# A change to a kernel

A Trainium2 kernel in Tile. Each change is traced through the code before it is run; then its result is given, and at the end why.

## The inputs

From the reference program:

~~~python
kernel_name = 'mk_adj_resnorm_d4_adj_256_2de995'
~~~

The reference program's inputs, by name, type and shape:

~~~text
x: float32 [3327, 256]
adj: int32 [3327, 3327]
L0_gnn_W_src_w: float32 [256, 256]
L0_gnn_W_src_b: float32 [256]
L0_gnn_W_tgt_w: float32 [256, 256]
L0_gnn_W_tgt_b: float32 [256]
L0_gnn_a_w: float32 [256]
L1_gnn_W: float32 [256, 256]
L1_gnn_a: float32 [512]
L2_gnn_W_fc: float32 [256, 256]
L2_gnn_b_fc: float32 [256]
L2_gnn_w_att: float32 [512]
L2_gnn_b_att: float32 []
L3_gnn_t: float32 []
L3_gnn_W1: float32 [4, 256, 64]
L3_gnn_a1: float32 [4, 128]
L3_gnn_W2: float32 [4, 256, 64]
L3_gnn_a2: float32 [4, 128]
~~~

## The kernel

This version passes the check below. Parts that the changes do not touch are left out, as marked.

~~~python
from contextlib import ExitStack
import concourse.bass as bass
import concourse.tile as tile
from concourse import mybir
from concourse.masks import make_identity
from concourse._compat import with_exitstack
F32 = mybir.dt.float32
BF16 = mybir.dt.bfloat16
I32 = mybir.dt.int32
U32 = mybir.dt.uint32
U16 = mybir.dt.uint16
AF = mybir.ActivationFunctionType
ALU = mybir.AluOpType
AX = mybir.AxisListType
PSUM = bass.MemoryType.PSUM
DRAM = bass.MemoryType.DRAM
P = 128
BANK = 512
SLOPE = 0.2
EPS = 1e-5
BIG = 1e30
KMAX = 56
FIRST = 3
BASE = 4096
SETS = (4, 7, 9, 6)
LEVELS = {
    4: (56, 37, 33, 29),
    6: (56, 39, 35, 33, 30, 27),
    7: (56, 39, 36, 34, 32, 29, 27),
    9: (56, 40, 37, 35, 33, 32, 30, 28, 26),
}
FAR = 1e6
ROW = 260
# ... lines 34 to 39 stand in the diff
    tc: tile.TileContext,
    x: bass.AP,
    x_t: bass.AP,
    adj: bass.AP,
    adj_t: bass.AP,
    w_src_t: bass.AP,
    b_src: bass.AP,
    w_tgt_t: bass.AP,
    b_tgt: bass.AP,
    a_w: bass.AP,
    l1_w_t: bass.AP,
    l1_a: bass.AP,
    l2_w: bass.AP,
    l2_b: bass.AP,
    l2_att: bass.AP,
    l2_batt: bass.AP,
    l3_w1: bass.AP,
    l3_a1: bass.AP,
    l3_w2: bass.AP,
    l3_a2: bass.AP,
    out: bass.AP,
):
    nc = tc.nc
    n, dim = x.shape
    nt = -(-n // P)
    kc = dim // P
    heads = l3_w1.shape[0]
    hd = l3_w1.shape[2]
    assert dim == kc * P and heads * hd == dim
    def rows_of(it):
        return min(P, n - it * P)
    ctx.enter_context(nc.allow_non_contiguous_dma(reason="biases as columns, weights by heads"))
    const = ctx.enter_context(tc.tile_pool(name="const", bufs=1))
    nodes = ctx.enter_context(tc.tile_pool(name="nodes", bufs=1))
    small = ctx.enter_context(tc.tile_pool(name="small", bufs=4))
    dram = ctx.enter_context(tc.tile_pool(name="dram", bufs=1, space=DRAM))
    ident = const.tile([P, P], F32, name="ident")
    make_identity(nc, ident)
    minus_half = const.tile([P, 1], F32, name="minus_half")
    nc.vector.memset(minus_half, -0.5)
    h = [nodes.tile([P, dim], F32, name=f"h{it}") for it in range(nt)]
    at_d = dram.tile([nt * P, n], BF16, name="at_d")
    assert n <= BASE
    table_d = dram.tile([n + 1, ROW], F32, name="table_d")
    EARLY = sum(SETS[:-1])
    w1 = const.tile([P, kc, dim + 2], F32, name="w1")
    feats_d = dram.tile([EARLY * P, dim + 2], F32, name="feats_d")
    rate1_d, *rate3_d = [
        [
            dram.tile([nh * (nt // 4 + (b < nt % 4)), P], F32, name=f"rate{x}{b}_d")
# ... lines 90 to 103 left out
    def load_row(work, src, name, tag=None):
        size = src.shape[0]
        if tag is None:
            t = work.tile([P, size], F32, tag="row_" + name, name=name, bufs=1)
        else:
            t = work.tile([P, size], F32, tag=tag, name=name, bufs=4)
        nc.sync.dma_start(
            t, bass.AP(tensor=src.tensor, offset=src.offset, ap=[[0, P], [1, size]])
# ... lines 112 to 117 left out
    def dots(work, dst, weight, row, nh):
        for c in range(kc):
            t = work.tile([P, dim], F32, tag="spread", name="dots", bufs=4)
            nc.vector.tensor_mul(t, weight[:, c, :dim], row)
            nc.vector.tensor_reduce(
                dst[:, c, :], t.rearrange("p (h d) -> p h d", h=nh), axis=AX.X, op=ALU.add
            )
    def attend(it, prob, proj, pool, psum, acc, col, width, copies):
        pn = rows_of(it)
        for g, j0 in enumerate(range(0, nt, 4)):
# ... lines 128 to 137 left out
            if whole < len(js):
                parts.append((rows_of(js[-1]), whole, whole + 1))
            for w, lo, hi in parts:
                if copies[g % len(copies)] == "v":
                    nc.vector.tensor_copy(pt[:w, lo:hi, :pn], ptp[:w, lo:hi, :pn])
                else:
                    nc.scalar.copy(pt[:w, lo:hi, :pn], ptp[:w, lo:hi, :pn])
# ... lines 145 to 185 left out
        for s, it in enumerate(block):
# ... lines 187 to 200 left out
        for s, it in enumerate(block):
# ... lines 202 to 209 left out
    def sparse0(lost):
        GROUP, TURNS, LEAD, SPREAD = 4, 22, 8, 8
        starts = [sum(SETS[:s]) for s in range(len(SETS))]
        with ExitStack() as s0:
            const0 = s0.enter_context(tc.tile_pool(name="s_const", bufs=1))
            io0 = s0.enter_context(tc.tile_pool(name="s_io", bufs=2))
            gath = s0.enter_context(tc.tile_pool(name="gath", bufs=1))
            ps0 = s0.enter_context(tc.tile_pool(name="s_ps", bufs=2, space=PSUM))
# ... lines 218 to 238 left out
            for c in range(kc):
                t = io0.tile([P, dim], F32, tag="minus", name="dots0")
                nc.vector.tensor_mul(t, w_tgt[:, c, :dim], a_row)
                nc.vector.tensor_reduce(w_tgt[:, c, dim : dim + 1], t, axis=AX.X, op=ALU.add)
# ... lines 243 to 249 left out
            nc.scalar.copy(a_ps[:, dim : dim + 1], ones[:, :1])
# ... lines 251 to 256 left out
            code = const0.tile([65, BANK], BF16, name="code")
            nc.vector.memset(code, 0.0)
            nc.vector.memset(code[64:65, :], 1.0)
            for row, pattern in ((0, [[16, BANK // 16], [0, 16]]), (32, [[0, BANK // 16], [1, 16]])):
                digit = io0.tile([P, PIECE], I32, tag="adj_i", name="digit", bufs=3)
                nc.gpsimd.iota(digit[:33, :BANK], pattern=pattern, base=0, channel_multiplier=0)
                nc.vector.tensor_copy(code[row : row + 1, :], digit[row : row + 1, :BANK])
            leads = const0.tile([65, len(banks_n), P], BF16, name="leads")
            nc.vector.memset(leads, 1.0)
            for b, (lo, _) in enumerate(banks_n):
                nc.vector.memset(leads[64:65, b, :], float(lo))
            upto = const0.tile([P, P], F32, name="upto")
            digit = io0.tile([P, PIECE], I32, tag="adj_i", name="digit", bufs=3)
            nc.gpsimd.iota(digit[:, :P], pattern=[[1, P]], base=0, channel_multiplier=0)
            nc.vector.tensor_copy(upto, digit[:, :P])
            own_i = const0.tile([P, nt], U32, name="own_i")
            for s, size in enumerate(SETS):
                nc.gpsimd.iota(
                    own_i[:, starts[s] : starts[s] + size], pattern=[[P, size]], base=0,
                    channel_multiplier=1,
                )
            marks = const0.tile([P, nt, 2], F32, name="own_marks")
            nc.vector.tensor_copy(marks[:, :, 0], own_i)
            minus_own = const0.tile([P, nt], F32, name="minus_own")
            nc.vector.tensor_scalar_mul(minus_own, own_i, -1.0)
            diag_i = const0.tile([P, nt], I32, name="diag_i")
            nc.vector.memset(diag_i, 0)
            for lo, hi in ((0, n // P), (n // P, nt)):
                if lo < hi:
                    nc.scalar.dma_start(
                        diag_i[: min(P, n - lo * P), lo:hi],
                        bass.AP(
                            tensor=adj.tensor, offset=adj.offset + lo * P * (n + 1),
                            ap=[[n + 1, min(P, n - lo * P)], [P * (n + 1), hi - lo]],
                        ),
                    )
            nc.vector.tensor_copy(marks[:, :, 1], diag_i)
            counts = const0.tile([P, nt, len(pieces) + 2], F32, name="counts")
            nc.vector.memset(counts, 0.0)
            nc.vector.tensor_scalar(
                counts[:, :, len(pieces)], marks[:, :, 1], -1.0, -float(KMAX),
                op0=ALU.mult, op1=ALU.add,
            )
            x_t_p = x_t.rearrange("(c p) n -> p c n", p=P)
# ... lines 301 to 307 stand in the diff
                s = max(s for s in range(len(SETS)) if starts[s] <= it)
                at0 = (it - starts[s]) * P
                return own_d[s][at0 : at0 + P, :]
            def columns_of(it):
                pn = rows_of(it)
                xt = io0.tile([P, kc, P], F32, tag="xt", name="xt", bufs=4)
                nc.sync.dma_start(xt[:, :, :pn], x_t_p[:, :, it * P : it * P + pn])
                return xt, pn
            def project(p, xt, pn, weight, bias=None):
                for k in range(kc):
                    nc.tensor.matmul(
                        p[:pn, : weight.shape[2]], xt[:, k, :pn], weight[:, k, :],
                        start=(k == 0), stop=(k == kc - 1 and bias is None),
                    )
                if bias is not None:
                    nc.tensor.matmul(
                        p[:pn, : weight.shape[2]], ones[:1, :pn], bias, start=False, stop=True
                    )
            def targets(it):
                xt, pn = columns_of(it)
                row = io0.tile([P, ROW], F32, tag="row", name="row", bufs=3)
                if pn < P:
                    nc.vector.memset(row, 0.0)
                pt = ps0.tile([P, BANK], F32, tag="acc", name="pt")
                project(pt, xt, pn, w_tgt, bt_row)
# ... lines 333 to 339 stand in the diff
                yield
                pss = ps0.tile([P, BANK], F32, tag="v", name="pss", bufs=3)
                project(pss, xt, pn, w_src, bs_row)
                yield
                minus = io0.tile([P, dim + 1], F32, tag="minus", name="minus")
                if pn < P:
                    nc.vector.memset(minus, 0.0)
                    nc.scalar.dma_start(own_rows(it)[pn:, AT_X : AT_X + dim], minus[pn:, :dim])
                nc.scalar.mul(minus[:pn], pss[:pn, : dim + 1], -1.0)
# ... lines 349 to 355 stand in the diff
                dram.tile([size * P, dim], F32, name=f"sums{s}_d") for s, size in enumerate(SETS)
            ]
            def chunks_of(w):
                if w == BANK:
                    half = BANK // 2
                    return [
                        lambda v, lo=lo: v.rearrange("p (x i) -> p x i", x=2)[
                            :, :, lo : min(half, lo + 52)
                        ]
                        for lo in range(0, half, 52)
                    ]
                count = -(-w // 104)
                ends = [w * c // count for c in range(count + 1)]
                return [lambda v, lo=lo, hi=hi: v[:, lo:hi] for lo, hi in zip(ends, ends[1:])]
            chunks = [chunks_of(hi - lo) for lo, hi in banks_n]
            len_c = sum(map(len, chunks))
            placed = {}
            listed = {}
            def steps_of(s):
                return SETS[s] * (len(banks_n) + 2) + 8
            def neighbours(s):
                size = SETS[s]
                keys = io0.tile([P, max(SETS)], F32, tag="keys", name="keys")
                ranks = io0.tile([P, max(SETS)], F32, tag="ranks", name="ranks")
                ranks_i = io0.tile([P, max(SETS)], U32, tag="ranks_i", name="ranks_i")
                key_rows = io0.tile([P, max(SETS) * P], F32, tag="key_rows", name="key_rows", bufs=1)
                payloads, loaded, cast, filled, cands, founds = [], {}, {}, {}, {}, {}
                of_rows = {}
                all_pieces = [(t, p) for t in range(size) for p in range(len(pieces))]
                units = [(t, b) for t in range(size) for b in range(len(banks_n))]
                def load(t, p):
                    lo, hi = pieces[p]
                    it, pn = starts[s] + t, rows_of(starts[s] + t)
                    adj_i = loaded[t, p] = io0.tile(
                        [P, PIECE], I32, tag="adj_i", name="adj_i", bufs=3
                    )
                    copy_rows(
                        nc.sync, adj_i[:pn, : hi - lo], adj[it * P : it * P + pn, lo:hi]
                    )
                def convert(t, p):
                    lo, hi = pieces[p]
                    it, pn = starts[s] + t, rows_of(starts[s] + t)
                    adj_b = cast[t, p] = io0.tile(
                        [P, PIECE], BF16, tag="adj_b", name="adj_b", bufs=3
                    )
                    if pn < P:
                        nc.vector.memset(adj_b, 0.0)
                    nc.scalar.activation(
                        adj_b[:pn, : hi - lo], loaded.pop((t, p))[:pn, : hi - lo], AF.Copy,
                        accum_out=counts[:pn, it, p : p + 1],
                    )
                def fill(t, b):
                    lo, hi = banks_n[b]
                    w, at0 = hi - lo, lo % PIECE
                    adj_b = cast[t, lo // PIECE]
                    v = filled[t, b] = ps0.tile([P, BANK], F32, tag="v", name="v", bufs=3)
                    nc.tensor.matmul(v[:, :w], leads[:, b, :], code[:, :w], start=True, stop=False)
                    own0 = (starts[s] + t) * P
                    own = lo <= own0 < hi
                    nc.tensor.matmul(
                        v[:, :w], raised, adj_b[:, at0 : at0 + w], start=False, stop=not own
                    )
                    if own:
                        wo = min(P, hi - own0)
                        nc.tensor.matmul(
                            v[:, own0 - lo : own0 - lo + wo], raised, minus_one[:, :wo],
                            start=False, stop=True,
                        )
                def scan(t, b):
                    if b == 0:
                        cands[t] = io0.tile([P, 8 + 8 * len_c], F32, tag="cand", name="cand")
                    spread = cands[t][:, 8:].rearrange("p (f c) -> p c f", f=8)
                    v, w = filled.pop((t, b)), banks_n[b][1] - banks_n[b][0]
                    c0 = sum(map(len, chunks[:b]))
                    for c, view in enumerate(chunks[b]):
                        nc.vector.max(spread[:, c0 + c, :], view(v[:, :w]))
                def sort(t):
                    cand = cands.pop(t)
                    few = cand[:, : 8 + FIRST * len_c]
                    nc.vector.max(cand[:, :8], cand[:, 8 + FIRST * len_c :])
                    found = founds[t] = io0.tile([P, KMAX], F32, tag="found", name="found")
                    for r in range(0, KMAX, 8):
                        nc.vector.max(found[:, r : r + 8], few)
                        if r + 8 < KMAX:
                            nc.vector.match_replace(
                                out=few, in_to_replace=found[:, r : r + 8], in_values=few,
                                imm_value=0.0,
                            )
# ... lines 444 to 450 stand in the diff
                    )
                    nc.scalar.copy(payload[:, KMAX:], marks[:, it, :])
                    payloads.append(payload)
                    junk = io0.tile([P, KMAX], F32, tag="junk_f", name="junk")
                    missing = counts[:, it, len(pieces) + 1 :]
                    nc.vector.tensor_scalar(
# ... lines 457 to 462 stand in the diff
                        keys[:, t : t + 1], counts[:, it, len(pieces) + 1 :], AF.Identity,
                        bias=minus_own[:, it : it + 1], scale=-4096.0,
                    )
                    key_diag = io0.tile([P, P], F32, tag="key_diag", name="key_diag")
                    nc.scalar.activation(key_diag, ident, AF.Copy, scale=keys[:, t : t + 1])
                    return key_diag
                def spread_key(t, key_diag):
                    row = ps0.tile([P, BANK], F32, tag="v", name="key_row", bufs=3)
                    nc.tensor.matmul(row[:, :P], ones, key_diag, start=True, stop=True)
                    return row
                def keep_key(t, row):
                    nc.scalar.copy(key_rows[:, t * P : (t + 1) * P], row[:, :P])
                turning = {}
                def turn_key(t, stage):
                    if t < 0 or t >= size:
                        return
                    if stage == 0:
                        turning[t] = key(t)
                    elif stage == 1:
                        turning[t] = spread_key(t, turning[t])
                    else:
                        keep_key(t, turning.pop(t))
                for k in all_pieces[:3]:
                    load(*k)
                convert(*all_pieces[0])
                for g in range(-2, len(units)):
                    if g + 2 < len(units):
                        t, b = units[g + 2]
                        if b % 2 == 0:
                            at = all_pieces.index((t, b // 2))
                            if at + 1 < len(all_pieces):
                                convert(*all_pieces[at + 1])
                            if at + 3 < len(all_pieces):
                                load(*all_pieces[at + 3])
                        fill(t, b)
                    if g >= 0:
                        t, b = units[g]
                        scan(t, b)
                        if b == 0:
                            of_rows[t] = sources(starts[s] + t)
                            next(of_rows[t])
                        if b in (3, 5):
                            next(of_rows[t])
# ... lines 506 to 513 left out
                for stage in range(3):
                    yield
                    turn_key(size - 1, stage)
                yield
                yield
                for t in range(size):
                    junk = io0.tile([P, max(SETS) * P], U16, tag="junk_r", name="junk2", bufs=1)
                    nc.vector.tensor_scalar(
                        junk[:, : size * P], key_rows[:, : size * P], keys[:, t : t + 1], 0.0,
                        op0=ALU.is_gt, op1=ALU.add, accum_out=ranks[:, t : t + 1],
                    )
                nc.vector.tensor_copy(ranks_i[:, :size], ranks[:, :size])
                placed[s] = ranks_i, payloads
                if s == 0:
                    permute(size, ranks, ranks_i, payloads)
                yield
            def permute(size, ranks, ranks_i, payloads):
                at = io0.tile([P, 2, max(SETS)], F32, tag="places", name="places", bufs=1)
                tile_i, tile_f, row_f = ranks_i[:, :size], at[:, 0, :size], at[:, 1, :size]
                nc.vector.tensor_scalar(
                    tile_i, tile_i, 7, None, op0=ALU.logical_shift_right
                )
                nc.vector.tensor_copy(tile_f, tile_i)
                nc.vector.scalar_tensor_tensor(
                    row_f, tile_f, -float(P), ranks[:, :size], op0=ALU.mult, op1=ALU.add
                )
                cols = size * (KMAX + 2)
                assert cols <= BANK and n >= P
                sorted_ps = ps0.tile([P, BANK], F32, tag="v", name="sorted", bufs=3)
                for t in range(size):
                    unit = io0.tile([P, P], F32, tag="key_diag", name="unit")
                    nc.vector.tensor_scalar(
                        unit, upto, row_f[:, t : t + 1], None, op0=ALU.is_equal
                    )
                    pick = io0.tile([P, max(SETS)], F32, tag="keys", name="pick")
                    nc.vector.tensor_scalar(
                        pick[:, :size], upto[:, :size], tile_f[:, t : t + 1], None, op0=ALU.is_equal
                    )
                    moving = io0.tile(
                        [P, size, KMAX + 2], F32, tag="moving", name="moving"
                    )
                    nc.vector.tensor_tensor(
                        moving, payloads[t][:, None, :].to_broadcast([P, size, KMAX + 2]),
                        pick[:, :size, None].to_broadcast([P, size, KMAX + 2]), op=ALU.mult,
                    )
                    nc.tensor.matmul(
                        sorted_ps[:, :cols], unit, moving.rearrange("p t k -> p (t k)"),
                        start=(t == 0), stop=(t == size - 1),
                    )
                lst = io0.tile([P, max(SETS), KMAX + 2], U32, tag="lst", name="lst")
                nc.vector.tensor_copy(
# ... lines 565 to 583 stand in the diff
                nc.vector.tensor_scalar(
                    pen[:, : SETS[s]], listed[s][:, : SETS[s], KMAX + 1], 0.0, -FAR,
                    op0=ALU.is_equal, op1=ALU.mult,
                )
            tiles = [(s, t) for s, size in enumerate(SETS) for t in range(size)]
            places = {key: LEVELS[SETS[key[0]]][key[1]] for key in tiles}
            def cuts_of(kt):
                ends = list(range(0, kt, GROUP)) + [kt]
                if kt % GROUP == 1:
                    ends[-2] -= 1
                return list(zip(ends, ends[1:]))
            parts = [(key, k0, k1) for key in tiles for k0, k1 in cuts_of(places[key])]
            SHIFT = (12 - len(parts)) % TURNS
            held = {}
            between = []
# ... lines 599 to 605 stand in the diff
                )
            def gather(q):
                (s, t), k0, k1 = parts[q]
                if (s, t) not in held:
                    gather_own(s, t)
                entry = held[s, t]
                g = gath.tile([P, GROUP, ROW], F32, tag=f"g{(q + SHIFT) % TURNS}", name="g")
                for k in range(k0, k1):
                    nc.gpsimd.indirect_dma_start(
                        out=g[:, k - k0, :], out_offset=None, in_=table_d[:, :],
                        in_offset=bass.IndirectOffsetOnAxis(
                            ap=entry["lst"][:, k : k + 1], axis=0
                        ),
                    )
                    if k % 2 and between:
                        between.pop(0)()
                entry["g"][k0] = g
            def lay_out(s, t):
                entry, kt = held[s, t], places[s, t]
                minus = entry["minus"] = ps0.tile([P, BANK], F32, tag="minus", name="minus_ps")
                nc.scalar.copy(minus[:, : dim + 1], entry["own"][:, : dim + 1])
                if kt < KMAX:
                    at = nt + starts[s] + t
                    nc.scalar.copy(lost[:, at : at + 1], entry["lst"][:, kt : kt + 1])
            def largest(y, rows, minus_src, m):
                nc.vector.tensor_tensor(
                    y, rows, minus_src[:, None, :].to_broadcast([P, m, dim + 1]), op=ALU.max
                )
            def weighted(y, sc):
                nc.vector.scalar_tensor_tensor(
                    y, y, 1.0, a_ps[:, : dim + 1], op0=ALU.mult, op1=ALU.mult, accum_out=sc
                )
            def score(q):
                (s, t), k0, k1 = parts[q]
                entry, kt, m = held[s, t], places[s, t], k1 - k0
                own, g, minus_src = entry["own"], entry["g"][k0], entry["minus"][:, : dim + 1]
                if k0 == 0:
                    entry["sc"] = io0.tile([P, KMAX + 1], F32, tag="sc", name="sc", bufs=3)
                    y_own = io0.tile([P, 1, dim + 1], F32, tag="y_own", name="y_own", bufs=1)
                    largest(y_own, own[:, None, AT_TGT : AT_TGT + dim + 1], minus_src, 1)
                sc = entry["sc"]
                y = io0.tile([P, GROUP, dim + 1], F32, tag="y0", name="y0")
                largest(y[:, :m, :], g[:, :m, : dim + 1], minus_src, m)
                if k0 == 0:
# ... lines 650 to 656 left out
            def weights(s, t):
                entry = held[s, t]
                kt, sc = places[s, t], entry["sc"]
                top = io0.tile([P, 1], F32, tag="top", name="top")
                nc.vector.tensor_reduce(
                    top, sc[:, : kt + 1], axis=AX.X, op=ALU.max, negate=True
                )
                total = entry["total"] = io0.tile([P, 1], F32, tag="total", name="total", bufs=3)
                w = entry["w"] = io0.tile([P, KMAX + 1], F32, tag="w0", name="w0", bufs=3)
# ... lines 666 to 668 left out
            def combine(s, t, i):
                entry = held[s, t]
                kt, w = places[s, t], entry["w"]
                k0, k1 = cuts_of(kt)[i]
                g = entry["g"][k0]
# ... lines 674 to 677 left out
                if i == 0:
                    entry["acc"] = ps0.tile([P, 2, dim], F32, tag="acc", name="acc0")
                    own_row = entry["own"][:, AT_TGT : AT_TGT + dim]
# ... lines 681 to 683 left out
                acc, m = entry["acc"], k1 - k0
# ... lines 685 to 694 left out
            def add_input(s, t):
                entry = held[s, t]
                inv = io0.tile([P, 1], F32, tag="inv0", name="inv0")
                nc.vector.reciprocal(inv, entry["total"])
                y = entry["y"] = io0.tile([P, dim], F32, tag="hs", name="hs")
                nc.vector.scalar_tensor_tensor(
                    y, entry["acc"][:, 0, :], inv, entry["own"][:, AT_X : AT_X + dim],
                    op0=ALU.mult, op1=ALU.add,
                )
                nc.vector.scalar_tensor_tensor(
                    y, entry["acc"][:, 1, :], inv, y, op0=ALU.mult, op1=ALU.add
                )
            def put_back(s, t):
                entry = held.pop((s, t))
                nc.gpsimd.indirect_dma_start(
                    out=sums_d[s][:, :],
                    out_offset=bass.IndirectOffsetOnAxis(
                        ap=entry["lst"][:, KMAX : KMAX + 1], axis=0
                    ),
                    in_=entry["y"][:, :], in_offset=None,
# ... lines 715 to 721 left out
            def finish_sums(s):
                for _ in settle(s):
                    pass
            def settle(s):
# ... lines 726 to 737 left out
                size = SETS[s]
                nc.vector.tensor_scalar(rstd[:, :size], mv[:, :size, 1], EPS, None, op0=ALU.add)
# ... lines 740 to 757 left out
            def load_next():
                nc.sync.dma_start(w1[:, :, :dim], l1_w_t.rearrange("(c p) f -> p c f", p=P))
                for v in (l1_a[dim:], l1_a[:dim]):
                    t = io0.tile([P, dim], F32, tag="minus", name="row1")
                    nc.sync.dma_start(
                        t, bass.AP(tensor=v.tensor, offset=v.offset, ap=[[0, P], [1, dim]])
                    )
                    rows1.append(t)
            def early_bank():
                return ps0.tile([P, BANK], F32, tag="v", name="early", bufs=3)
            def dots_next(x):
                for c in range(kc):
                    t = io0.tile([P, dim], F32, tag="hs", name="dots1")
                    nc.vector.tensor_mul(t, w1[:, c, :dim], rows1[x])
                    nc.vector.tensor_reduce(
                        w1[:, c, dim + x : dim + x + 1], t, axis=AX.X, op=ALU.add
                    )
            def turn_next(it):
# ... lines 776 to 781 left out
                nc.scalar.copy(ht, bank[:, : kc * P].rearrange("p (k i) -> p k i", k=kc))
            def project_next(it):
                ht, p = turned1.pop(it), early_bank()[:, : dim + 2]
                project(p, ht, P, w1)
                f = io0.tile([P, ROW], F32, tag="row", name="feat1", bufs=3)
                last = p[:, dim : dim + 1]
                nc.scalar.activation(f[:, dim : dim + 1], last, AF.Exp)
                nc.scalar.activation(f[:, dim + 1 : dim + 2], last, AF.Exp, scale=SLOPE - 1.0)
                nc.scalar.activation(
                    columns1[:, it : it + 1], p[:, dim + 1 :], AF.Exp, scale=1.0 - SLOPE
                )
                nc.scalar.activation(f[:, :dim], p[:, :dim], AF.Copy, scale=f[:, dim : dim + 1])
                at0 = it * P
                nc.sync.dma_start(feats_d[at0 : at0 + P, :], f[:, : dim + 2])
                for b, block in enumerate(blocks):
                    if it == block[-1]:
                        m, t = early_bank()[:, :P], len(block)
                        nc.tensor.matmul(
                            m[:t], columns1[:, block[0] : block[0] + t], ident, start=True,
                            stop=True,
                        )
                        row = io0.tile([P, P], F32, tag="key_diag", name="rate_rows1")
                        nc.scalar.copy(row[:t], m[:t])
                        nc.sync.dma_start(rate1_d[b][:, :], row[:t])
            none = io0.tile([1, ROW], F32, tag="row", name="none", bufs=3)
            nc.vector.memset(none, 0.0)
            nc.vector.memset(none[:, dim : dim + 1], -FAR)
            nc.scalar.dma_start(table_d[0:1, :], none)
            first = neighbours(0)
            for it in range(nt):
                for _ in targets(it):
                    pass
                next(first, None)
                next(first, None)
            for _ in first:
                pass
            ends, begins = {}, {}
            for q, (key, k0, k1) in enumerate(parts):
                if k1 == places[key]:
                    ends[q] = key
                if k0 == 0 and key[1] == 0:
                    begins[key[0]] = q
            due = {}
            def at_step(q, what, *args):
                due.setdefault(q, []).append(lambda: what(*args))
            def once_placed(q, what, *args):
                due_gathers.setdefault(q, []).append(lambda: what(*args))
            due_gathers = {}
            for q, (key, k0, _) in enumerate(parts):
# ... lines 831 to 839 stand in the diff
                for i in range(count):
                    at_step(q + 1 + i * SPREAD // max(count, SPREAD), combine, *key, i)
                at_step(q + 10, add_input, *key)
                at_step(q + 13, between.append, lambda key=key: put_back(*key))
                if key[1] == SETS[key[0]] - 1 and key[0] < len(SETS) - 1:
                    at_step(q + 21, take, key[0])
                    at_step(q + 27, finish_sums, key[0])
                    at_step(q + 33, finish_root, key[0])
                    at_step(q + 37, finish, key[0])
            at = begins[len(SETS) - 1]
            at_step(at - 12, load_next)
            at_step(at - 6, dots_next, 0)
            at_step(at - 4, dots_next, 1)
            for s in range(len(SETS) - 1):
                for it in range(starts[s], starts[s] + SETS[s]):
                    at_step(at, turn_next, it)
                    at_step(at + 2, project_next, it)
                    at += 2
                if s == len(SETS) - 3:
                    at = max(at, begins[len(SETS) - 1] + 38)
            for s in range(1, len(SETS)):
                lo, hi = starts[s] * P, min(n, (starts[s] + SETS[s]) * P)
                copy_rows(nc.sync, own_d[s][: hi - lo, AT_X : AT_X + dim], x[lo:hi, :])
# ... lines 863 to 871 stand in the diff
                owed[at] = steps
            for q in range(LEAD):
                gather(q)
            done = 0
            for q in range(len(parts)):
                left = [(d, c) for d, c in owed.items() if d >= q]
                goal = max((-(-(c - done) // (d - q + 1)) for d, c in left), default=0)
                for _ in range(goal):
                    while next(ahead[0], ahead) is ahead:
                        ahead.pop(0)
                    done += 1
                for what in due.pop(q, []):
                    what()
                if q + LEAD < len(parts):
                    for what in due_gathers.pop(q + LEAD, []):
                        what()
                    gather(q + LEAD)
                score(q)
                if q in ends:
                    weights(*ends[q])
            for q in sorted(due):
                for what in due[q]:
                    what()
                while between:
                    between.pop(0)()
            assert not between
            nc.vector.tensor_reduce(lost[:, :nt], counts, axis=AX.X, op=ALU.add)
            def last_group():
                s = len(SETS) - 1
                take(s)
                for _ in range(4):
                    yield
                yield from settle(s)
                finish_root(s)
                yield
                for lo in range(0, SETS[s], 6):
                    finish(s, lo, lo + 6)
                    yield
            return last_group()
    def dense0():
        with ExitStack() as l0:
            work = l0.enter_context(tc.tile_pool(name="work0", bufs=2))
            proj0 = l0.enter_context(tc.tile_pool(name="proj0", bufs=1))
# ... lines 915 to 917 left out
            io0 = l0.enter_context(tc.tile_pool(name="io0", bufs=2))
            relus = l0.enter_context(tc.tile_pool(name="relus", bufs=8))
            ps_sc = l0.enter_context(tc.tile_pool(name="ps_sc", bufs=2, space=PSUM))
            ps0 = l0.enter_context(tc.tile_pool(name="ps0", bufs=1, space=PSUM))
# ... lines 922 to 973 left out
            def finish0(it, z):
# ... lines 975 to 978 left out
                nc.vector.tensor_reduce(top[:pn], z[:pn], axis=AX.X, op=ALU.max, negate=True)
# ... lines 980 to 987 left out
            for it in range(nt):
# ... lines 989 to 1008 left out
                for lo, hi in zip(cuts, cuts[1:]):
# ... lines 1010 to 1030 left out
                    for q in range(G):
                        groups = [g for g in range(P // G) if g * G + q < pn]
                        for c in range(kc):
                            rs = []
                            for g in groups:
# ... lines 1036 to 1048 left out
                                rs.append(r)
# ... lines 1050 to 1064 left out
                for _ in pending:
                    pass
                pending = finish0(it, z)
            for _ in pending:
                pass
    def layers(rs, early=0, rest=None):
        work = rs.enter_context(tc.tile_pool(name="work", bufs=2))
        feats = rs.enter_context(tc.tile_pool(name="feats", bufs=1))
        rates = rs.enter_context(tc.tile_pool(name="rates", bufs=1))
        edges = rs.enter_context(tc.tile_pool(name="edges", bufs=3))
# ... lines 1075 to 1083 left out
        class Layer:
# ... lines 1085 to 1100 left out
            def project(self, j, ht, banks):
# ... lines 1102 to 1110 left out
                if self.leaky:
# ... lines 1112 to 1122 left out
                    size, at0 = len(blocks[b]), j - blocks[b][0]
# ... lines 1124 to 1129 left out
                    nc.scalar.activation(
                        self.columns[:, : nh * size].rearrange("p (h s) -> p h s", h=nh)[
# ... lines 1132 to 1135 left out
                else:
# ... lines 1137 to 1141 left out
                    for s in range(3):
                        nc.scalar.copy(f[:pn, s, : dim + 1], v[:pn])
# ... lines 1144 to 1146 left out
            def send_rates(self, b, banks):
                m, t = misc(banks), self.nh * len(blocks[b])
                nc.tensor.matmul(m[:t, :P], self.columns[:, :t], ident, start=True, stop=True)
                row = work.tile([P, P], F32, tag="spread", name="rate_rows", bufs=4)
                nc.scalar.copy(row[:t], m[:t, :P])
                nc.gpsimd.dma_start(self.rate_d[b][:, :], row[:t])
# ... lines 1153 to 1162 left out
            def weigh(self, j, b, at, h_of):
# ... lines 1164 to 1167 left out
                nc.vector.scalar_tensor_tensor(
                    e[:pn, : c1 - c0], self.rate[b][:pn, h_of, : c1 - c0], q,
                    at[:pn, : c1 - c0], op0=ALU.max, op1=ALU.mult,
                )
                return e
        def adjacent(j, b, first=False):
# ... lines 1174 to 1176 left out
            at = edges.tile([P, wide], BF16, tag="at", name="at")
            if not first:
                copy_rows(nc.sync, at[:pn, :w], at_d[j * P : j * P + pn, c0:c1])
                return at
            at_i = edges.tile([P, wide], I32, tag="e", name="at_i", bufs=8)
            copy_rows(nc.sync, at_i[:pn, :w], adj_t[j * P : j * P + pn, c0:c1])
            nc.scalar.copy(at[:pn, :w], at_i[:pn, :w])
            copy_rows(nc.scalar, at_d[j * P : j * P + pn, c0:c1], at[:pn, :w])
            return at_i
        def turn(it, banks):
# ... lines 1187 to 1193 left out
            nc.scalar.copy(
# ... lines 1195 to 1213 left out
        def work_off(steps=1):
            while steps and pending:
                if next(pending[0], pending) is pending:
                    pending.pop(0)
                else:
                    steps -= 1
        def work_until(done):
            while not done():
                assert pending
                work_off()
        def one_head(layer, nxt, banks_next):
            for b, block in enumerate(blocks):
                work_until(lambda: not layer.leaky or layer.rate[b] is not None)
                accs = [bank(s) for s in range(len(block))]
                for j in range(nt):
                    pj = rows_of(j)
                    work_until(lambda: layer.feat[j] is not None)
                    at = adjacent(j, b, layer is l1)
                    if layer.leaky:
                        e = layer.weigh(j, b, at, 0)
                    for s, it in enumerate(block):
                        pn = rows_of(it)
                        for part in range(1 if layer.leaky else 3):
                            f = layer.feat[j] if layer.leaky else layer.feat[j][:, part, :]
                            a = e if layer.leaky else at
# ... lines 1239 to 1245 left out
                    if layer is l1 and b == 0:
                        work_off(2 if j > 10 else 1)
                        fetch([j + 3])
                        if j > early and late:
                            l1.load_rates(late.pop(0))
# ... lines 1251 to 1264 left out
                pending.append(prepare(nxt, b, banks_next, normed=False))
        def many_heads(layer, nxt, finish):
            pairs = layer.nh // 2
            for b, block in enumerate(blocks):
# ... lines 1269 to 1273 left out
                for j in range(nt):
                    pj = rows_of(j)
                    work_until(lambda: layer.feat[j] is not None)
                    at = adjacent(j, b)
                    es = [layer.weigh(j, b, at, h_of) for h_of in range(layer.nh)]
# ... lines 1279 to 1301 left out
                for x, (lo, hi) in enumerate(parts):
                    for p in range(pairs):
                        nc.scalar.copy(o[:, p, lo:hi], accs[x][p][:, : hi - lo])
                for x, (lo, hi) in enumerate(parts):
                    nc.scalar.copy(sums[:, lo:hi], accs[x][pairs][:, : hi - lo])
                pending.append(finish(b, o, sums))
        def staged(units, stages):
            last = max(at for _, at in units) + max(lag for lag, _ in stages)
            for step in range(last + 1):
                for lag, what in reversed(stages):
                    for unit, at in units:
                        if at + lag == step:
# ... lines 1314 to 1334 left out
        def finish_hidden(b, o, sums):
# ... lines 1336 to 1341 left out
            def spread(u):
# ... lines 1343 to 1359 left out
                nc.scalar.copy(t[:, :, : hi - lo], m[:, :, : hi - lo])
# ... lines 1361 to 1365 left out
            def elu(u):
                lo, hi = cols(u)
                v, t = o[:, :, lo:hi], held.pop(u[0])[:, :, : hi - lo]
# ... lines 1369 to 1375 left out
            yield from staged(units, [(0, spread), (3, scale), (6, elu), (7, project)])
# ... lines 1377 to 1381 left out
        def finish_last(b, o, sums):
# ... lines 1383 to 1413 left out
            def add(s):
                it = block[s]
                pn = rows_of(it)
                v, t = held.pop(s)
# ... lines 1418 to 1424 left out
            yield from staged([(s, s) for s in range(len(block))], [(0, back), (3, add)])
# ... lines 1426 to 1439 left out
        def load_heads(w, a):
            def load(t):
# ... lines 1442 to 1447 left out
                for s, name in enumerate(("src", "dst")):
                    r = work.tile([P, dim], F32, tag="spread", name=name, bufs=4)
                    nc.sync.dma_start(
                        r.rearrange("p (h d) -> p h d", h=heads),
                        bass.AP(
# ... lines 1453 to 1456 left out
                    rows.append(r)
# ... lines 1458 to 1473 left out
        for b, block in enumerate(blocks):
            if block[-1] < early:
                late.append(b)
            else:
                assert block[0] >= early
                pending.append(prepare(l1, b, (7,)))
# ... lines 1480 to 1485 left out
        if early:
            l1.load_rates(late.pop(0))
# ... lines 1488 to 1491 left out
        def second():
            made.append(
# ... lines 1494 to 1519 left out
    with ExitStack() as fs:
        ps_f = fs.enter_context(tc.tile_pool(name="ps_f", bufs=1, space=PSUM))
        most = small.tile([P, 2], F32, tag="most", name="most")
        nc.vector.tensor_reduce(most[:, 0:1], lost, axis=AX.X, op=ALU.max)
# ... lines 1524 to 1534 left out
def build(arrays):
# ... lines 1536 to 1541 left out
    args.append(
# ... lines 1543 to 1580 left out
~~~

## The check

Each version is built for the chip and then run in the instruction-level simulator with its race detector on. The run must end, and the outputs must be finite and agree with the reference within bounds. A version can fail by a data race, a semaphore race, a deadlock, NaN or inf, wrong values, a read of memory that it has not written, or a refusal by the build. The simulator fills memory that was never written with NaN and refuses most reads of bytes that still belong to an earlier tile. Tile gives a tile its slot at its first write; tiles of one tag take their slots in the order in which the code first writes them, while other ready work may be reordered; a deadlock over slots is found when the kernel is built.

## Change 1, to the kernel above

~~~diff
--- before.py
+++ after.py
@@ -34,6 +34,7 @@
 AT_X = 257
 AT_TGT = 513
 OWN = 773
+AT_LIST = OWN
 @with_exitstack
 def gat_stack(
     ctx: ExitStack,
@@ -301,7 +302,7 @@
             own_d = []
             for s, size in enumerate(SETS):
                 lo, hi = starts[s] * P, min(n, (starts[s] + size) * P)
-                own_d.append(dram.tile([size * P, OWN], F32, name=f"own{s}_d"))
+                own_d.append(dram.tile([size * P, OWN if s == 0 else AT_LIST + KMAX + 2], F32, name=f"own{s}_d"))
                 if s == 0:
                     copy_rows(nc.gpsimd, own_d[s][: hi - lo, AT_X : AT_X + dim], x[lo:hi, :])
             def own_rows(it):
@@ -333,7 +334,7 @@
                 yield
                 nc.scalar.copy(row[:pn], pt[:pn, :ROW])
                 nc.scalar.dma_start(table_d[1 + it * P : 1 + it * P + pn, :], row[:pn])
-                nc.scalar.dma_start(own_rows(it)[:, AT_TGT:], row)
+                nc.scalar.dma_start(own_rows(it)[:, AT_TGT:OWN], row)
                 yield
             def sources(it):
                 xt, pn = columns_of(it)
@@ -349,7 +350,7 @@
                 nc.scalar.dma_start(own_rows(it)[:, : dim + 1], minus)
                 yield
             lists_d = [
-                dram.tile([size * P, KMAX + 2], U32, name=f"lists{s}_d")
+                dram.tile([size * P, AT_LIST + KMAX + 2], F32, name=f"lists{s}_d")
                 for s, size in enumerate(SETS)
             ]
             sums_d = [
@@ -444,7 +445,7 @@
                 def note(t):
                     it, found = starts[s] + t, founds.pop(t)
                     payload = io0.tile(
-                        [P, KMAX + 2], U32 if s else F32, tag=f"pay{t}", name="payload", bufs=1
+                        [P, KMAX + 2], F32, tag=f"pay{t}" if s == 0 else "pay", name="payload", bufs=1 if s == 0 else 3
                     )
                     nc.vector.tensor_scalar(
                         payload[:, :KMAX], found, 1.0 - BASE, 0.0, op0=ALU.add, op1=ALU.max
@@ -457,6 +458,8 @@
                         junk, found, BASE - 0.5, 0.0, op0=ALU.is_lt, op1=ALU.add,
                         accum_out=missing,
                     )
+                    if s:
+                        nc.scalar.dma_start(own_d[s][t * P : (t + 1) * P, AT_LIST:], payload)
                 def key(t):
                     it = starts[s] + t
                     nc.scalar.activation(
@@ -565,19 +568,32 @@
                     lst[:, :size, :].rearrange("p t k -> p (t k)"), sorted_ps[:, :cols]
                 )
                 listed[0] = lst
+            staged = {}
             def write_list(s, t):
-                ranks_i, payloads = placed[s]
-                nc.gpsimd.indirect_dma_start(
-                    out=lists_d[s][:, :],
-                    out_offset=bass.IndirectOffsetOnAxis(ap=ranks_i[:, t : t + 1], axis=0),
-                    in_=payloads[t][:, :], in_offset=None,
-                )
+                if t < SETS[s]:
+                    stage = staged[s, t] = io0.tile([P, AT_LIST + KMAX + 2], F32, tag="stage", name="stage")
+                    nc.sync.dma_start(stage, own_d[s][t * P : (t + 1) * P, :])
+                if t:
+                    ranks_i, _ = placed[s]
+                    nc.gpsimd.indirect_dma_start(
+                        out=lists_d[s][:, :],
+                        out_offset=bass.IndirectOffsetOnAxis(ap=ranks_i[:, t - 1 : t], axis=0),
+                        in_=staged.pop((s, t - 1))[:, :], in_offset=None,
+                    )
             def read_lists(s):
+                while between:
+                    between.pop(0)()
+                read = io0.tile([P, AT_LIST + KMAX + 2], F32, tag="stage", name="read")
+                read = read[:, : max(SETS) * (KMAX + 2)].rearrange("p (t k) -> p t k", k=KMAX + 2)
+                nc.sync.dma_start(
+                    read[:, : SETS[s], :],
+                    lists_d[s].rearrange("(t p) k -> p t k", p=P)[:, :, AT_LIST:],
+                )
                 lst = io0.tile([P, max(SETS), KMAX + 2], U32, tag="lst", name="lst")
-                nc.gpsimd.dma_start(
-                    lst[:, : SETS[s], :], lists_d[s].rearrange("(t p) k -> p t k", p=P)
-                )
                 listed[s] = lst
+                return read
+            def keep_lists(s, read):
+                nc.scalar.copy(listed[s][:, : SETS[s], :], read[:, : SETS[s], :])
             pens = {}
             def judge(s):
                 pen = pens[s] = io0.tile([P, max(SETS)], F32, tag="pen", name="pen")
@@ -599,7 +615,10 @@
             def gather_own(s, t):
                 entry = held[s, t] = {"g": {}}
                 lst = entry["lst"] = listed[s][:, t, :]
-                own = entry["own"] = io0.tile([P, OWN], F32, tag="own", name="own_of", bufs=4)
+                own = entry["own"] = io0.tile([P, OWN], F32, tag="own", name="own_of", bufs=3)
+                if s:
+                    nc.sync.dma_start(own, lists_d[s][t * P : (t + 1) * P, :OWN])
+                    return
                 nc.gpsimd.indirect_dma_start(
                     out=own[:, :], out_offset=None, in_=own_d[s][:, :],
                     in_offset=bass.IndirectOffsetOnAxis(ap=lst[:, KMAX : KMAX + 1], axis=0),
@@ -831,9 +850,11 @@
                 if k0 == 0:
                     if key[1] == 0:
                         at_step(q, judge, key[0])
-                        at_step(q, lay_out, *key)
+                        if key[0]:
+                            once_placed(q - 2, gather_own, *key)
+                        at_step(q - 2 if key[0] else q, lay_out, *key)
                     else:
-                        once_placed(q - 3, gather_own, *key)
+                        once_placed(q - 2, gather_own, *key)
                         at_step(q - 2, lay_out, *key)
             for q, key in ends.items():
                 count = len(cuts_of(places[key]))
@@ -863,9 +884,12 @@
             ahead, owed, steps = [], {}, 0
             for s in range(1, len(SETS)):
                 at = begins[s] - LEAD - 2
-                at_step(at, read_lists, s)
+                reads = {}
+                at_step(at - 1, lambda s, reads: reads.update({s: read_lists(s)}), s, reads)
+                at_step(at, lambda s, reads: keep_lists(s, reads[s]), s, reads)
+                at -= 2
                 at -= SETS[s] // 2 + 1
-                for it in range(SETS[s]):
+                for it in range(SETS[s] + 1):
                     at_step(at, between.append, lambda s=s, it=it: write_list(s, it))
                 ahead.append(neighbours(s))
                 steps += steps_of(s)
~~~

### Trace

1. The diff in order.
- `AT_LIST = OWN` = 773.
- `own_d[s]` for s>0 widens from 773 to 831 F32 columns.
- The target row goes to columns `AT_TGT:OWN`.
- `lists_d[s]` becomes `[size*P, 831]` F32.
- Payloads are F32, with tags pay0..pay3 for s=0 and tag `pay` with bufs=3 otherwise. For s>0 each is sent to `own_d[s][..., AT_LIST:]` on the scalar queue.
- `write_list` loads a whole own row into tag `stage` (io0, bufs=2) and scatters the previous tile.
- `read_lists` drains `between`, reads the list columns into `stage`, and `keep_lists` converts them to U32.
- `gather_own` for s>0 is a plain sync load, and tag `own` drops from bufs=4 to 3.
- Steps for `gather_own`, `lay_out`, the reads and the list writes move.

2. Is every column of an `own_d` row written before `stage` reads it? `minus` covers 0:257, x covers 257:513, `row` covers 513:773 (260 columns, equal to `ROW`), and the payload covers 773:831 (58). For pn<P, `row` and `minus` are zeroed over all rows, and `own_rows(it)[pn:, AT_X : AT_X + dim]` gets zeros. All 831 columns have a writer.

3. Are those writers earlier in code than the load? `targets` runs for every tile first, and the x copies precede the main loop. `sources` and `note` sit inside `neighbours(s)`, which `owed[at]` finishes by the step that appends the list writes. At q = d the goal is `c - done`, so nothing is left over, and `placed[s]` is set before the last yield. Tile orders the DRAM reads after those writes with its own semaphores. Closed.

4. Step numbers for s=1. Set 0 with levels 56, 37, 33, 29 cuts into 14+10+9+8 = 41 parts, so `begins[1]` = 41. `at` = 41-8-2 = 31; `read_lists` runs at 30, `keep_lists` at 31, list writes are appended at 29-4 = 25. Eight closures go in; `gather` pops up to two per step, so steps 25 to 28 take them if nothing is queued ahead. If `put_back` items are ahead, `while between: between.pop(0)()` in `read_lists` drains the rest. An item drained early is still behind its `add_input` (q+10 against q+13), so `entry["y"]` exists.

5. The `stage` ring by hand. Call 0 loads tile 0 into slot A. Call 1 loads tile 1 into slot B and scatters A. Call 2 loads tile 2 into A, whose only reader, scatter 0, is already in the code. A middle trip repeats this. Call 7 has `t < SETS[s]` false and scatters tile 6. `ranks_i[:, t - 1 : t]` matches `staged.pop((s, t - 1))`. `read` then takes the next slot after its scatter. It uses 9*58 = 522 of 831 columns, and `keep_lists` is its last reader. No circular wait.

6. Does the plain load give the row the indirect gather gave? The scatter puts own row i at row rank(i), with its payload in the same row. Formerly `lst[:, KMAX]` was the set-local index (`own_i` has base 0 per set), used to fetch that same row. Row t*P+p now holds that data in columns 0:773. `sums_d` is still scattered by the KMAX column. Values agree.

7. Dtypes. Every payload entry is an integer of at most a few thousand: the column from `1.0 - BASE`, the own index and the diagonal. F32 holds these exactly; ScalarE computes in FP32, and its copy into U32 therefore loses nothing. All new sync and scalar DMAs are F32 to F32, so the Trainium skill's rule that a casting DMA must come from GpSimd is not touched; removing the old gpsimd read leaves no cast. The s=0 path keeps F32 payloads and 773 columns.

8. Is `held` ready where it is used? For the first tile of s=1, `once_placed(39)` fires when q+8 = 39, at step 31. `due` runs before `due_gathers`, so `keep_lists` comes first. `lay_out` is at step 39 and finds the entry. The later `gather(41)` at step 33 sees the key in `held` and does not load again.

9. Can `own` with three slots lock? Tile t+3 is first written at step q0-10; tile t is last read by `add_input` at qe+10. With q0 = qe+1+n1+n2, code order is clean only for n1+n2 of 19 or more. Set 0: q0(3)=33 gives step 23, and `add_input(0)` is also at 23 but in `due`, ahead of the gather. Set 2 ends with 8, 8, 7, 7 parts. For n1+n2 = 14 the load stands at qe+5 and the release at qe+10, five steps later in the code.

10. Does that inversion close a cycle? The first consumer of own(t+3) is `lay_out` at q0-2 = qe+13, after `add_input(t)` at qe+10. `add_input(t)` needs scores, weights and combines of tile t, an `acc` bank and an `hs` slot, none of which comes from own(t+3). The load is delayed while other ready work passes it. Later sync loads placed before `add_input(t)` do not need it either. The wait ends.

11. Other tags. `minus` in PSUM has two banks: at q-2 only the previous tile's is live, as within a set. `lst` has two slots: set s-2's last `put_back` is long past by `begins[s]-10`. `hs`: a `put_back` delayed by about five steps lands near qe+18, before the y of tile t+2 at qe+24 or later. `pay` with three slots: each payload's last accessor for s>0 is its own DMA, since only `permute` reads `payloads`, and only for s=0. `take(1)` falls at 126, while set 2's list writes are at 89 and set 3's at 172, so the queue does not hold up the sums.

12. Are all `lists_d` rows written before the reads? Every tile's scatter precedes `read_lists` in code, and ranks over distinct keys cover each row once. `gather_own` reads `[t*P:(t+1)*P, :OWN]` of the same DRAM tile afterwards, and no later write follows. Scatter indices are unique within each DMA.

13. Space. `stage` adds 2*3324 = 6648 B per partition; `own` gives back 3092 B and the payloads 2*232 = 464 B. Net growth is about 3.1 KB against roughly 208 KiB usable. Several pool tiles are left out, so no total can be formed; this stays an open risk.

14. Names. `staged` here is local to `sparse0`; the function `staged` lives in `layers`. `reads` is fresh for each s and passed as an argument, so no late binding goes wrong.

15. Weighing. No printed line yields a race, stale data or a wrong index. The riskiest new access is the three-slot `own` load placed before its slot's release; `lay_out` at q-2, later than `add_input` at q+10 of tile t, closes it. The remaining doubt is SBUF space. The forecast is a pass.

Verdict before the run: it passes the check (chance of passing: 77 in 100).

### Result

The version passed the check. It also gave the right result on a Trainium2 chip.

## Why change 1 passed

A near version produced NaN or inf:

~~~text
NonfiniteError: lists1_d_206 has 7424 nan elements, 14.285714285714285%
~~~

From that version to this one:

~~~diff
--- before.py
+++ after.py
@@ -582,4 +582,6 @@
                     )
             def read_lists(s):
+                while between:
+                    between.pop(0)()
                 read = io0.tile([P, AT_LIST + KMAX + 2], F32, tag="stage", name="read")
                 read = read[:, : max(SETS) * (KMAX + 2)].rearrange("p (t k) -> p t k", k=KMAX + 2)
@@ -886,5 +888,5 @@
                 at_step(at - 1, lambda s, reads: reads.update({s: read_lists(s)}), s, reads)
                 at_step(at, lambda s, reads: keep_lists(s, reads[s]), s, reads)
-                at -= 1
+                at -= 2
                 at -= SETS[s] // 2 + 1
                 for it in range(SETS[s] + 1):
~~~

The place most likely to break is the last scatter of each set, which stands in `between` as a closure and reaches the program only when it is popped. A read traced before that pop has no dependency on the scatter: Tile orders accesses by the order in which the code issues them.

For set 1, `begins[1]` is 41, `read_lists` runs at step 30 and `keep_lists` at 31. In the near version, `at -= 1` put the eight closures at step 26. `put_back` of set 0's first tile is appended at that same step (13 + 13) and stands ahead of them, so nine closures wait. The gathers of steps 26 to 29 pop two each, eight in all. The scatter of tile 6 was left over when the read was issued.

The message fits exactly: 7424 is 128 × 58, one tile's list columns, and 14.2857% is one part in seven.

With `at -= 2` the closures enter at step 25 ahead of that `put_back`, and the last scatter is popped at step 28. `while between: between.pop(0)()` in `read_lists` guarantees the order whatever is queued. The run tests both edits together; either alone is not run. Set 2 in the near version would also have had one of its ten closures left at step 95: the gather of step 90 takes the short part 27 to 29 and pops only one, so the gathers of steps 90 to 94 pop nine. The deciding rule comes from the code and the message.

The trace in hindsight. The forecast was right. Step 4 decided it: it counted eight closures at 25 against the read at 30, allowed for `put_back` items ahead, and named the drain that closes the gap. Step 12 used that result for the written rows. Step 15, however, ranked the three-slot `own` load as riskiest, while the near run points to the leftover scatter.

Step 3 rested partly on the yield count of `neighbours`, some of whose lines are left out. Step 13 could form no space total; the build settles that doubt. The pass on the simulator and on the chip also settles the slot inversion of steps 9 and 10 for this build.

To carry over. When writes are queued as closures and popped a few per step, count the closures, including others queued at the same step, against the pops before the step that reads their output, or find a drain in front of that read.
